# A change to a kernel

A Trainium2 kernel in raw Bass. Each change is traced through the code before it is run; then its result is given, and at the end why.

## The inputs

From the reference program:

~~~python
kernel_name = 'mk_adj_preln_d4_adj_r2_d4a346'
~~~

The reference program's inputs, by name, type and shape:

~~~text
x: float32 [4096, 128]
adj: float32 [4096, 4096]
L0_gnn_weight: float32 [128, 128]
L0_gnn_bias: float32 [128]
L1_gnn_weight: float32 [256, 128]
L2_gnn_W: float32 [128, 128]
L3_gnn_W1: float32 [128, 128]
L3_gnn_b1: float32 [128]
L3_gnn_W2: float32 [128, 128]
L3_gnn_b2: float32 [128]
~~~

## The kernel

This version passes the check below. Parts that the changes do not touch are left out, as marked.

~~~python
import numpy as np
import concourse.bass as bass
from concourse import mybir
from contextlib import ExitStack
F32, BF16, F8, I32, U32 = (mybir.dt.float32, mybir.dt.bfloat16, mybir.dt.float8e4, mybir.dt.int32,
                           mybir.dt.uint32)
ALU = mybir.AluOpType
ACT = mybir.ActivationFunctionType
AX = mybir.AxisListType.X
ts, ds = bass.ts, bass.ds
P = 128
G = 4
# ... lines 13 to 15 left out
MIN_DENOMINATOR = 1e-10
DISTANCE_EPS = 1e-10
# ... lines 18 to 23 stand in the diff
def program(nc, x, adj, w0, b0, w1, w2, w31, b31, w32, b32, out):
    N, F = x.shape
    NT = N // P
    NG = NT // G
    FE = F + 1
    FW = 3 * FE
    BPB = 512 // P
    ctx = ExitStack()
    with ctx:
        def sb(name, shape, dt):
            return ctx.enter_context(nc.sbuf_tensor(name, shape, dt))
        def sem(name):
            return ctx.enter_context(nc.semaphore(name))
        adjT_dram = nc.dram_tensor("adjT_panels", (NT, P, NT * P // 2), BF16).ap()
        feat_dram = nc.dram_tensor("pool_features", (N + 1, F), F32).ap()
        g2_dram = nc.dram_tensor("last_features", (N, F), F32).ap()
        X = sb("X", [P, NT, F], F32)
        spare = sb("partsA", [P, NT * FW], BF16)
        partsA = spare[:, :].rearrange("p (t w) -> p t w", t=NT)
        partsB = sb("partsB", [P, NT, FW], BF16)
        side = sb("side", [P, NT, F], F32)
        rows = sb("rows", [P, 2, N], F32)
        panel = sb("panel", [P, G, NT, P], F8)
# ... lines 47 to 49 left out
        gath = sb("gath", [P, 2, LIST + 8, F], F32)
        gsc = sb("gsc", [P, G, FE], F32)
        rem = sb("rem", [P, G, FE], F32)
        agg = sb("agg", [P, G, FE], F32)
        xg = sb("xg", [P, G, F], F32)
# ... lines 55 to 61 stand in the diff
        rstd = sb("rstd", [P, G], F32)
        W = {k: sb(k, [P, F], F32) for k in ("W0", "W1a", "W1b", "W2", "W31", "W32")}
        B = {k: sb(k, [P, F], F32) for k in ("b0", "b31", "b32")}
        ident = sb("ident", [P, P], F32)
# ... lines 66 to 69 left out
        block_code = sb("block_code", [P, NT, 7], BF16)
        eps_ln = sb("eps_ln", [P, 1], F32)
        eps_dist = sb("eps_dist", [P, 1], F32)
        ones_col = sb("ones_col", [P, 1], F32)
# ... lines 74 to 91 stand in the diff
        general_mask, general_cap = hT[:, 0:64], hT[:, 64:128]
        general_new, general_acc = hn[:, 0, :], hn[:, 1, :]
# ... lines 94 to 97 left out
        sqg = sb("sqg", [P, G], F32)
        sqh = sb("sqh", [P, G], F32)
# ... lines 100 to 113 stand in the diff
        SDEG = sb("SDEG", [P, NT], F32)
        SSTD = sb("SSTD", [P, NT], F32)
        D2INV = sb("D2INV", [P, NT], F32)
        sg = sb("sg", [P, G, TOP], F32)
        bank = [ctx.enter_context(nc.psum_tensor(f"bank{i}", [P, 512], F32)) for i in range(8)]
        psT, psW, psV = bank[6], bank[7], bank[5]
        sq_junk = bank[4][:, :].rearrange("p (q f) -> p q f", q=G)
        s_loaded = sem("inputs_loaded")
        s_const = sem("constants_ready")
# ... lines 123 to 132 left out
        s_gsc = sem("operand_ready")
# ... lines 134 to 142 left out
        s_code_used = sem("codes_used")
        s_list = sem("list_chain")
        s_prod = sem("product_in_psum")
        s_agg = sem("product_taken")
        s_lprod = sem("layer_product_in_psum")
        s_sum = sem("layer_product_taken")
# ... lines 149 to 155 stand in the diff
        s_gen_used = sem("general_chunk_used")
        s_gen = sem("general_chain")
        s_load = [sem(f"panel_loaded{i}") for i in range(G)]
        s_tri = sem("first_codes_in_psum")
        s_first = sem("first_chunk_ready")
        s_fp = sem("first_features_in_psum")
# ... lines 162 to 168 stand in the diff
        s_ssh = sem("h_squares_ready")
        s_nn = sem("norms_ready")
# ... lines 171 to 194 left out
        waited = {k: sem(f"{k}_has_waited") for k in ("pe", "act", "dve", "pool")}
        block = ctx.enter_context(nc.Block())
        class Count:
            def __init__(self, base):
                self.base, self.k = base, 0
            def up(self):
                self.k += 1
                return self.base + self.k
# ... lines 203 to 206 left out
        def grp(t, g):
            return t[:, ds(g * G, G)]
        def turns(eng, body, first=0):
            body(first, True)
            with eng.Fori(first + 1, NG) as g:
                body(g, False)
        @block.sync
        def _(sp):
# ... lines 215 to 217 left out
            sp.dma_start(X[:, :, :], x.rearrange("(t p) f -> p t f", p=P)).then_inc(s_loaded, 16)
            for t, a in loads:
                sp.dma_start(t[:, :], a).then_inc(s_loaded, 16)
            for k, a in (("b0", b0), ("b31", b31), ("b32", b32)):
                sp.dma_start(B[k][:, :], a.partition_broadcast(P)).then_inc(s_loaded, 16)
            sp.wait_ge(s_const, 1)
            sp.dma_start(feat_dram[N:N + 1, :], zero_row[:, :]).then_inc(s_loaded, 16)
            def load_rows(g, q, peeled):
                t = g * G + q
                if not (peeled and q < 2):
                    sp.wait_ge(s_tr, 4 * (t - 1))
                sp.dma_start(rows[:, q % 2, :], adj[ts(t, P), :]).then_inc(s_rows[q % 2], 16)
            def store_panel(g, q):
                t = g * G + q
                sp.wait_ge(s_panel, 4 * (t + 1) + 2)
                sp.dma_start(adjT_dram[ds(t, 1), :, :].rearrange("a p n -> p (a n)"),
                             panel[:, q, :, :].rearrange("p b i -> p (b i)").bitcast(BF16)).then_inc(s_stored[q], 16)
            def turn(g, peeled):
                for q in range(G):
                    load_rows(g, q, peeled)
                    if not (peeled and q == 0):
                        if q:
                            store_panel(g, q - 1)
                        else:
                            store_panel(g - 1, G - 1)
            turns(sp, turn)
            store_panel(NG - 1, G - 1)
            for q in range(G):
# ... lines 246 to 252 stand in the diff
                        m = t * (N // 64) + c
                        sp.wait_ge(s_gen_used, m + 1)
                        sp.dma_start(general_mask[:, :], adj[ts(t, P), ts(c, 64)]).then_inc(s_gen_m, 16)
                        sp.dma_start(rows[:, :, :].rearrange("p a n -> p (a n)"),
                                     feat_dram[ts(c, 64), :].rearrange("j f -> (j f)").partition_broadcast(P)
                                     ).then_inc(s_gen_f, 16)
            def load_panel(g, q):
                sp.dma_start(panel[:, q, :, :].rearrange("p b i -> p (b i)").bitcast(BF16),
                             adjT_dram[ds(g * G + q, 1), :, :].rearrange("a p n -> p (a n)")
                             ).then_inc(s_load[q], 16)
            def turn(g, peeled):
                for q in range(G):
                    if not peeled:
                        sp.wait_ge(s_tri, 8 * (g * G + q - G + 1))
                    load_panel(g, q)
            turns(sp, turn)
            for ps in range(1, 5):
                def turn(g, peeled):
                    for q in range(G):
                        if peeled and ps == 1:
                            sp.wait_ge(s_tri, 8 * (NT - G + q + 1))
                        else:
                            sp.wait_ge(s_lprod, (g + (ps - 1) * NG) * G + q - G + 1)
                        load_panel(g, q)
                turns(sp, turn)
# ... lines 278 to 284 stand in the diff
                pe.wait_ge(s_norm, n + 1)
                for q in range(G):
                    i = pe.transpose(psT[:, q * P:(q + 1) * P], hn[:, q, :], ident[:, :])
                i.then_inc(s_hTp, 1)
                pe.wait_ge(s_hT, n + 1)
                pe.wait_ge(s_gsc, m + 1)
                ws = {0: ["W0"], 1: ["W1b", "W1a"], 2: ["W2"], 3: ["W31", "W32"]}[s]
                for w, o in zip(ws, (psW, psV)):
# ... lines 293 to 298 left out
            turns(pe, lambda g, peeled: aux(0, g))
# ... lines 300 to 309 left out
            def product_chunk(g, q, c, wait_parts):
# ... lines 311 to 313 left out
                if c == 0:
                    pe.wait_ge(s_agg, t + 1)
                pe.wait_ge(s_panel, 4 * t + c // 2 + 3)
                pe.wait_ge(s_code_used, 8 * t + c + 1)
                pe.sem_inc(waited["pe"], 1)
                for b in range(BPB):
                    j = c * BPB + b
                    i = pe.matmul(bank[q % 2][:, 0:FW], panel[:, q, j, :], parts_of[0][:, j, :],
                                  start=(j == 0), stop=(j == NT - 1))
# ... lines 323 to 329 stand in the diff
                for q in range(G):
                    before = (g, q - 1) if q else (g - 1, G - 1)
                    for c in range(NT // BPB):
                        if c % 2 == 0:
                            transposes(g, q, c // 2)
                        if not (peeled and q == 0):
                            product_chunk(*before, c, peeled and q == 1)
# ... lines 337 to 344 stand in the diff
                t = g * G + q
                pe.wait_ge(s_load[q], 16 * (g + 1))
                def tri_chunk(c):
                    pe.wait_ge(s_first, 8 * t + c + 1)
                    pe.sem_inc(waited["pe"], 1)
                    i = pe.matmul(bank[2 + c % 2][:, :], tri[:, :],
                                  panel[:, q, c * BPB:(c + 1) * BPB, :].rearrange("p b i -> p (b i)"),
# ... lines 352 to 355 left out
                for c in range(NT // BPB):
                    pe.wait_ge(s_first, 8 * t + c + 3)
                    pe.wait_ge(s_fp_used, 8 * t + c + 1)
                    pe.sem_inc(waited["pe"], 1)
                    for b in range(BPB):
# ... lines 361 to 375 left out
            def product(u, g, q, ps, first_group):
                T = (g + (ps - 1) * NG) * G + q
                pe.wait_ge(s_load[q], 16 * (g + ps * NG + 1))
                pe.wait_ge(s_sum, T + 1)
                pe.sem_inc(waited["pe"], 1)
# ... lines 381 to 386 left out
            def layer(u, ps, s):
                def turn(g, peeled):
                    for q in range(G):
                        product(u, g, q, ps, peeled)
                    if not peeled and s is not None:
                        aux(s, g - 1)
# ... lines 393 to 395 left out
            pe.wait_ge(s_fp_used, 8 * NT + 2)
# ... lines 397 to 423 left out
            pe.wait_ge(s_sum, 3 * NT + 4)
            def keys(g, peeled):
                for q in range(G):
                    t = g * G + q
                    pe.wait_ge(s_zs, t + 1)
                    for c in range(8):
                        pe.wait_ge(s_keyrow, 8 * t + c + 1)
                        o = bank[c]
# ... lines 432 to 434 left out
            with pe.Fori(0, NG) as g:
                keys(g, False)
            pe.wait_ge(s_keyrow, 8 * NT + 8)
# ... lines 438 to 444 stand in the diff
                n = g + s * NG
                act.wait_ge(s_mv, n + 1)
                act.activation(std[:, :], mv[:, :, 1], ACT.Sqrt, bias=eps_ln[:, 0:1]).then_inc(s_std, 1)
            def hT_of(s, g):
                act.wait_ge(s_hTp, g + s * NG + 1)
                act.activation(hT[:, :], psT[:, :], ACT.Relu).then_inc(s_hT, 1)
            def side_of(s, g):
                act.wait_ge(s_hw, g + s * NG + 1)
                act.copy(grp(side, g), psV[:, :].rearrange("p (q f) -> p q f", q=G)).then_inc(s_side, 1)
            def split(u, g):
                m = g + u * NG
                act.wait_ge(s_gsc, m + 2)
                act.copy(part(u, g, 0), gsc[:, :, :]).then_inc(s_p0, 1)
                act.wait_ge(s_rem, m + 2)
                act.copy(part(u, g, 1), rem[:, :, :]).then_inc(s_p1, 1)
            def turn(g, peeled):
                std_of(0, g)
                hT_of(0, g)
                if not peeled:
                    split(0, g - 1)
            turns(act, turn)
            split(0, NG - 1)
            def evac_panel(g, q, first_group):
# ... lines 468 to 471 left out
                for c in range(4):
                    act.wait_ge(s_tr, 4 * t + c + 1)
                    act.sem_inc(waited["act"], 1)
# ... lines 475 to 481 left out
            def turn(g, peeled):
                for q in range(G):
                    evac_panel(g, q, peeled)
                    if q == 2 and not peeled:
                        feat_store(g - 1)
                        split(1, g - 1)
# ... lines 488 to 492 left out
            def firsts(g, q):
                t = g * G + q
                for c in range(8):
                    act.wait_ge(s_tri, 8 * t + c + 1)
                    act.sem_inc(waited["act"], 1)
                    act.activation(first[:, q % 2, c * BPB:(c + 1) * BPB, :].rearrange("p b i -> p (b i)"),
                                   bank[2 + c % 2][:, :], ACT.Relu, saturate=False).then_inc(s_first, 1)
# ... lines 500 to 506 left out
            def turn(g, peeled):
                for q in range(G):
                    firsts(g, q)
                if not peeled:
                    after(2, 1, g - 1)
                std_of(1, g)
# ... lines 513 to 527 left out
            def turn(g, peeled):
                if not peeled:
                    after(3, 2, g - 1, ball_in)
                std_of(2, g)
# ... lines 532 to 540 left out
            def turn(g, peeled):
                if not peeled:
                    after(4, 3, g - 1)
                ball_out(g)
                std_of(3, g)
            turns(act, turn)
            after(4, 3, NG - 1)
            with act.Fori(0, NG) as g:
                act.wait_ge(s_zTp, g + 1)
                act.copy(zT[:, ds(g * G * P, G * P)], psT[:, :]).then_inc(s_zT, 1)
                act.wait_ge(s_sqTp, g + 1)
                act.copy(SQT[:, ds(g * G * P, G * P)], psW[0:3, :].bitcast(BF16)[:, 0:G * P]).then_inc(s_sqT, 1)
            act.wait_ge(s_zT, NG)
            def turn(g, peeled):
                for q in range(G):
                    t = g * G + q
                    if not (peeled and q < 2):
                        act.wait_ge(s_key, 8 * (t - 1))
                    act.copy(zs[:, q % 2, :], zT[:, ts(t, P)]).then_inc(s_zs, 1)
                    act.wait_ge(s_keyused, t + 1)
                    for c in range(8):
                        act.wait_ge(s_key, 8 * t + c + 1)
                        act.copy(rows[:, q % 2, c * 512:(c + 1) * 512], bank[c][:, :]).then_inc(s_keyrow, 1)
# ... lines 564 to 570 left out
            with act.Fori(0, NG) as g:
                act.wait_ge(s_gsc, g + 5 * NG + 2)
# ... lines 573 to 576 left out
            with act.Fori(0, NG // 2) as h:
                for r in range(2):
                    g = h * 2 + r
                    act.wait_ge(s_fin, g + 1)
                    act.dma_start(out[ds(g * G * P, G * P), :].rearrange("(t p) f -> p t f", p=P),
# ... lines 582 to 585 left out
        def _(pool):
            pool.memset(zero_row[:, :], 0.0).then_inc(s_const, 1)
            pool.memset(ident[:, :], 0.0).then_inc(s_const, 1)
            pool.wait_ge(s_const, 2)
            pool.affine_select(out=ident[:, :], in_=ident[:, :], compare_op=ALU.not_equal, fill=1.0, base=0,
                               pattern=[[-1, P]], channel_multiplier=1).then_inc(s_const, 1)
            pool.iota(code_row[:, :], pattern=[[-1, P]], base=P, channel_multiplier=0,
# ... lines 593 to 598 stand in the diff
            pool.memset(ones3[:, :], 1.0)
            pool.memset(gsc[:, :, F:FE], 1.0)
            pool.memset(wide[:, :, :], 0.0).then_inc(s_const, 1)
            pool.wait_ge(s_const, 4)
            pool.tensor_copy(identb[:, :], ident[:, :]).then_inc(s_const, 1)
            pool.tensor_tensor(diag_code[:, :], ident[:, :], code_row[:, :], ALU.mult).then_inc(s_const, 1)
# ... lines 605 to 610 stand in the diff
                pool.tensor_tensor(rem[:, :, :], gsc[:, :, :], part(u, g, 0), ALU.subtract).then_inc(s_rem, 1)
# ... lines 612 to 624 stand in the diff
                pool.tensor_copy(idx_now[:, q % 2, :], IDX[:, ds(t, 1), :].rearrange("p a k -> p (a k)")
# ... lines 626 to 635 stand in the diff
                if not peeled:
                    split(2, g - 1)
            turns(pool, turn)
            split(2, NG - 1)
            for u in (3, 4):
                with pool.Fori(0, NG) as g:
                    split(u, g)
            with pool.Fori(0, NG) as g:
                split(5, g)
            pool.wait_ge(s_g2, 16 * NG)
            def last_gathers(g, q):
                t = NT + g * G + q
                pool.wait_ge(s_gath_used, t + 1)
                pool.tensor_copy(idx_now[:, q % 2, 0:TOP], TI[:, ds(g * G + q, 1), :].rearrange("p a k -> p (a k)")
                                 ).then_inc(s_idx, 1)
                pool.wait_ge(s_idx, t + 1)
                pool.sem_inc(waited["pool"], 1)
# ... lines 653 to 670 stand in the diff
                return B[k][:, :].unsqueeze(1).to_broadcast([P, G, F])
            def normalise(s, g):
# ... lines 673 to 678 left out
                dve.sem_inc(waited["dve"], 1)
# ... lines 680 to 691 left out
            def operand(s, g):
# ... lines 693 to 695 left out
                ps = psW[:, :].rearrange("p (q f) -> p q f", q=G)
                if s == 3:
                    dve.tensor_tensor(gsc[:, :, 0:F], ps, per_row(grp(DINV, g)), ALU.mult).then_inc(s_gsc, 1)
                else:
                    dve.tensor_copy(gsc[:, :, 0:F], ps).then_inc(s_gsc, 1)
            def turn(g, peeled):
                if not peeled:
                    dve.wait_ge(s_norm, g)
                    dve.wait_ge(s_hTp, g)
                dve.tensor_copy(xg[:, :, :], grp(X, g)).then_inc(s_x, 1)
                normalise(0, g)
                if not peeled:
                    operand(0, g - 1)
            turns(dve, turn)
            operand(0, NG - 1)
            def take_product(T, q):
# ... lines 712 to 733 stand in the diff
                dve.sem_inc(waited["dve"], 1)
                dve.max(listed[:, q, 0:8], rest[:, :]).then_inc(s_list, 1)
                dve.wait_ge(s_list, c.up())
                dve.scalar_tensor_tensor(rest2[:, :], rest[:, :], listed[:, q, 7:8], rest[:, :],
                                         ALU.is_lt, ALU.mult).then_inc(s_list, 1)
# ... lines 739 to 757 stand in the diff
                gsc_free(1, g)
                if isinstance(g, int) and g == 0:
# ... lines 760 to 762 left out
                dve.tensor_tensor(tmp[:, :, :], agg[:, :, 0:F], bias3("b0"), ALU.add).then_inc(s_post, 1)
                dve.wait_ge(s_post, 2 * g + 1)
                dve.wait_ge(s_y, g + 1)
                dve.tensor_scalar(gsc[:, :, 0:F], tmp[:, :, :], 0.0, None, ALU.max).then_inc(s_post, 1)
                dve.wait_ge(s_post, 2 * g + 2)
                dve.sem_inc(s_gsc, 1)
# ... lines 769 to 778 stand in the diff
            dve.tensor_reduce(missing_n[:, :], missing[:, :], axis=AX, op=ALU.add).then_inc(s_deg, 1)
# ... lines 780 to 788 stand in the diff
                with dve.Fori(0, NT) as t:
                    dve.memset(general_acc[:, :], 0.0).then_inc(s_gen, 1)
                    with dve.Fori(0, CH) as c:
# ... lines 792 to 799 left out
                        dve.tensor_tensor(feats, feats, general_cap[:, :].unsqueeze(2).to_broadcast([P, 64, F]),
                                          ALU.min).then_inc(s_gen, 1)
                        dve.wait_ge(s_gen, k + 2)
                        dve.tensor_reduce(general_new[:, :], feats.rearrange("p j f -> p f j"), axis=AX,
# ... lines 804 to 808 left out
                        dve.sem_inc(s_gen_used, 1)
                    dve.tensor_copy(wide[:, ds(t, 1), :].rearrange("p a f -> p (a f)"), general_acc[:, :]
# ... lines 811 to 814 left out
            def pooled(g, q):
                t = g * G + q
                for c in range(8):
                    dve.wait_ge(s_fp, 8 * t + c + 1)
                    dve.tensor_reduce(gath[:, q % 2, LIST + c, :],
# ... lines 820 to 828 stand in the diff
                if not peeled:
                    operand(1, g - 1)
                c = Count(2 * NG + g * 3)
                dve.wait_ge(s_gath_used, (g + 1) * G + 2)
                dve.tensor_tensor(tmp[:, :, :], tmp[:, :, :], grp(wide, g), ALU.max).then_inc(s_post, 1)
                dve.wait_ge(s_post, c.up())
                dve.tensor_tensor(tmp[:, :, :], tmp[:, :, :], per_row(grp(NOROW, g)), ALU.add).then_inc(s_post, 1)
                dve.wait_ge(s_post, c.up())
                dve.tensor_tensor(xg[:, :, :], grp(X, g), tmp[:, :, :], ALU.add).then_inc(s_x, 1)
                dve.tensor_tensor(grp(X, g), grp(X, g), tmp[:, :, :], ALU.add).then_inc(s_post, 1)
                dve.wait_ge(s_post, c.up())
                normalise(1, g)
            turns(dve, turn)
# ... lines 842 to 848 left out
            def artanh(c, x_, s_base):
# ... lines 850 to 852 left out
                dve.tensor_scalar(V[7], t_, -1.0, 1.0, ALU.mult, ALU.add).then_inc(s_hyp, 1)
# ... lines 854 to 856 left out
                dve.scalar_tensor_tensor(V[2], t_, 1.0, V[8], ALU.add, ALU.mult).then_inc(s_ratio, 1)
# ... lines 858 to 861 left out
                for k in (9, 7, 5, 3):
                    dve.scalar_tensor_tensor(V[9], V[9], 1.0 / k, t2, ALU.add, ALU.mult).then_inc(s_hyp, 1)
                    dve.wait_ge(s_hyp, c.up())
                dve.scalar_tensor_tensor(V[9], V[9], 1.0, t_, ALU.add, ALU.mult).then_inc(s_hyp, 1)
# ... lines 866 to 875 left out
                dve.tensor_tensor(V[6], V[12], V[11], ALU.add).then_inc(s_hyp, 1)
                dve.wait_ge(s_hyp, c.up())
            ISTEPS = 26
            def operand_ball(g):
# ... lines 880 to 895 left out
                dve.tensor_scalar(V[7], V[7], -1.0, 1.0, ALU.mult, ALU.add).then_inc(s_hyp, 1)
# ... lines 897 to 908 left out
                for _i in range(ISTEPS - c.k):
                    dve.sem_inc(s_hyp, 1)
                dve.tensor_tensor(gsc[:, :, 0:F], psW[:, :].rearrange("p (q f) -> p q f", q=G), per_row(V[9]),
                                  ALU.mult).then_inc(s_gsc, 1)
                dve.wait_ge(s_gsc, g + 3 * NG + 2)
            def turn(g, peeled):
                for q in range(G):
                    take_product(g * G + q, q)
                if not peeled:
                    operand_ball(g - 1)
                c = Count(5 * NG + g * 2)
                dve.wait_ge(s_sum, (g + 1) * G + 4)
                dve.wait_ge(s_side, g + 2)
                dve.tensor_tensor(tmp[:, :, :], agg[:, :, 0:F], grp(side, g), ALU.add).then_inc(s_post, 1)
                dve.wait_ge(s_post, c.up())
                dve.tensor_tensor(xg[:, :, :], grp(X, g), tmp[:, :, :], ALU.add).then_inc(s_x, 1)
                dve.tensor_tensor(grp(X, g), grp(X, g), tmp[:, :, :], ALU.add).then_inc(s_post, 1)
                dve.wait_ge(s_post, c.up())
                normalise(2, g)
                dve.wait_ge(s_norm, g + 2 * NG + 1)
                half_square(g)
# ... lines 930 to 978 left out
            def turn(g, peeled):
                for q in range(G):
                    take_product((g + NG) * G + q, q)
                if not peeled:
                    operand(3, g - 1)
                dve.wait_ge(s_sum, (g + NG + 1) * G + 4)
                ball_out(g)
                c = Count(7 * NG + g)
                dve.tensor_tensor(xg[:, :, :], grp(X, g), tmp[:, :, :], ALU.add).then_inc(s_x, 1)
                dve.tensor_tensor(grp(X, g), grp(X, g), tmp[:, :, :], ALU.add).then_inc(s_post, 1)
                dve.wait_ge(s_post, c.up())
                normalise(3, g)
            turns(dve, turn)
            operand(3, NG - 1)
            def turn(g, peeled):
                for q in range(G):
                    take_product((g + 2 * NG) * G + q, q)
                dve.wait_ge(s_sum, (g + 2 * NG + 1) * G + 4)
                if not peeled:
                    dve.wait_ge(s_zTp, g)
                    dve.wait_ge(s_sqTp, g)
                c = Count(8 * NG + g * 12)
                dve.tensor_tensor(tmp[:, :, :], agg[:, :, 0:F], per_row(grp(DINV, g)), ALU.mult).then_inc(s_post, 1)
                dve.wait_ge(s_post, c.up())
                dve.tensor_tensor(tmp[:, :, :], tmp[:, :, :], bias3("b31"), ALU.add).then_inc(s_post, 1)
                dve.wait_ge(s_post, c.up())
                dve.scalar_tensor_tensor(xg[:, :, :], tmp[:, :, :], SLOPE, tmp[:, :, :], ALU.mult, ALU.max).then_inc(s_z, 1)
                dve.wait_ge(s_z, g + 1)
                for q in range(G):
                    dve.scalar_tensor_tensor(relu_junk[:, q, :], xg[:, q, :], 1.0, xg[:, q, :], ALU.mult,
                                             ALU.mult, accum_out=sqg[:, q:q + 1]).then_inc(s_post, 1)
                    dve.wait_ge(s_post, c.up())
                dve.tensor_copy(grp(SQ, g), sqg[:, :]).then_inc(s_post, 1)
                dve.wait_ge(s_post, c.up())
                dve.tensor_scalar(sqh[:, :], sqg[:, :], -0.5, None, ALU.mult).then_inc(s_post, 1)
                dve.wait_ge(s_post, c.up())
                dve.tensor_copy(sqp[:, :, 0], sqh[:, :]).then_inc(s_post, 1)
                dve.wait_ge(s_post, c.up())
                dve.tensor_tensor(sqr[:, :], sqh[:, :], sqp[:, :, 0], ALU.subtract).then_inc(s_post, 1)
                dve.wait_ge(s_post, c.up())
                dve.tensor_copy(sqp[:, :, 1], sqr[:, :]).then_inc(s_post, 1)
                dve.wait_ge(s_post, c.up())
                dve.tensor_tensor(sqp[:, :, 2], sqr[:, :], sqp[:, :, 1], ALU.subtract).then_inc(s_post, 1)
                dve.wait_ge(s_post, c.up())
                assert c.k == 12
                dve.sem_inc(s_sqp, 1)
            turns(dve, turn)
            def turn(g, peeled):
                for q in range(G):
                    t = g * G + q
                    dve.wait_ge(s_keyrow, 8 * (t + 1) + 8)
                    dve.sem_inc(waited["dve"], 1)
                    dve.max(top_v[:, q, :], rows[:, q % 2, :]).then_inc(s_top, 1)
                    dve.wait_ge(s_top, t + 1)
                    dve.sem_inc(waited["dve"], 1)
                    dve.max_index(top_i[:, q, :], top_v[:, q, :], rows[:, q % 2, :]).then_inc(s_keyused, 1)
                dve.wait_ge(s_keyused, (g + 1) * G + 2)
                dve.tensor_copy(grp(TK, g), top_v[:, :, 0:TOP]).then_inc(s_topi, 1)
                dve.tensor_copy(grp(TI, g), top_i[:, :, 0:TOP]).then_inc(s_topi, 1)
                dve.wait_ge(s_topi, 2 * (g + 1))
            turns(dve, turn)
            sq_all = SQ[:, :].unsqueeze(2).to_broadcast([P, NT, TOP])
            dve.scalar_tensor_tensor(D2[:, :, :], TK[:, :, :], -2.0, sq_all, ALU.mult, ALU.add).then_inc(s_w, 1)
# ... lines 1042 to 1044 left out
            dve.tensor_reduce(SSUM[:, :], S[:, :, :], axis=AX, op=ALU.add).then_inc(s_w, 1)
            dve.wait_ge(s_w, 3)
            dve.tensor_tensor(SDEG[:, :], SSUM[:, :], DEG[:, :], ALU.add).then_inc(s_w, 1)
# ... lines 1048 to 1050 left out
            def turn(g, peeled):
                gsc_free(5, g)
                if not peeled:
                    dve.wait_ge(s_g2, 16 * g)
                dve.tensor_tensor(gsc[:, :, 0:F], grp(side, g), per_row(grp(D2INV, g)), ALU.mult).then_inc(s_gsc, 1)
            turns(dve, turn)
            def last(g, r, peeled):
                LS = 4 + 1 + G * (TOP - 1) + 1
                c = Count(g * 16)
                dve.tensor_copy(sg[:, :, :], grp(S, g)).then_inc(s_last, 1)
                dve.wait_ge(s_last, c.up())
                for q in range(G):
# ... lines 1063 to 1069 stand in the diff
                        dve.wait_ge(s_last, c.up())
                    dve.scalar_tensor_tensor(agg[:, q, 0:F], gath[:, q % 2, TOP - 1, :], sg[:, q, TOP - 1:TOP],
                                             agg[:, q, 0:F], ALU.mult, ALU.add).then_inc(s_gath_used, 1)
                dve.wait_ge(s_gath_used, NT + (g + 1) * G + 2)
                dve.tensor_tensor(tmp[:, :, :], agg[:, :, 0:F], per_row(grp(D2INV, g)), ALU.mult).then_inc(s_last, 1)
                dve.wait_ge(s_last, c.up())
                dve.tensor_tensor(tmp[:, :, :], tmp[:, :, :], bias3("b32"), ALU.add).then_inc(s_last, 1)
# ... lines 1077 to 1079 left out
                dve.tensor_tensor(fin[:, r, :, :], grp(X, g), tmp[:, :, :], ALU.add).then_inc(s_last, 1)
                dve.wait_ge(s_last, c.up())
                assert c.k == 16, c.k
                dve.sem_inc(s_fin, 1)
# ... lines 1084 to 1102 left out
~~~

## The check

Each version is built for the chip and then run in the instruction-level simulator with its race detector on. The run must end, and the outputs must be finite and agree with the reference within bounds. A version can fail by a data race, a semaphore race, a deadlock, NaN or inf, wrong values, a read of memory that it has not written, or a refusal by the build. The simulator fills memory that was never written with NaN and refuses most reads of bytes that still belong to an earlier tile.

## Change 1, to the kernel above

~~~diff
--- before.py
+++ after.py
@@ -18,6 +18,8 @@
 SLOPE = 0.1
 TOP = 4
 LIST = 16
+BASE = 8
+MORE = (9, 10, 11, 12, 14, 16)
 FLT_MAX = float(np.finfo(np.float32).max)
 BALL_CLIP = float(np.float32(1.0) - np.float32(BALL_EPS))
 ARTANH_CLIP = float(0.5 * np.log((1.0 + BALL_CLIP) / (1.0 - BALL_CLIP)))
@@ -55,7 +57,6 @@
         hn = sb("hn", [P, G, F], F32)
         hT = sb("hT", [P, G * P], F32)
         tmp = sb("tmp", [P, G, F], F32)
-        relu_junk = sb("relu_junk", [P, G, F], BF16)
         st = sb("st", [P, G, nc.vector.BN_STATS_DIM], F32)
         mv = sb("mv", [P, G, nc.vector.BN_AGGR_DIM], F32)
         std = sb("std", [P, G], F32)
@@ -74,18 +75,24 @@
         ones3 = sb("ones3", [3, P], BF16)
         zero_row = sb("zero_row", [1, F], F32)
         cand = sb("cand", [P, NT, 8], F32)
+        relu_junk = cand[:, :, :].rearrange("p b k -> p (b k)").bitcast(BF16).rearrange("p (q f) -> p q f", q=G)
         rest = sb("rest", [P, NT * 7], F32)
         rest2 = sb("rest2", [P, NT * 7], F32)
         listed = sb("listed", [P, G, LIST], F32)
         found = sb("found", [P, G, NT + LIST], F32)
-        found_n = sb("found_n", [P, G], F32)
         IDX = sb("IDX", [P, NT, LIST], I32)
         idx_now = sb("idx_now", [P, 2, LIST], I32)
         DEG = sb("DEG", [P, NT], F32)
         FOUND = sb("FOUND", [P, NT], F32)
         missing = sb("missing", [P, NT], F32)
         missing_n = sb("missing_n", [P, 1], F32)
-        flag = sb("flag", [1, 1], I32)
+        LISTN = sb("LISTN", [P, NT], F32)
+        list_idx = sb("list_idx", [P, G, LIST], I32)
+        level = sb("level", [NT, 3, len(MORE)], F32)
+        longest = sb("longest", [NT, 2], F32)
+        upto = sb("upto", [NT, NT], F32)
+        parity = sb("parity", [NT, NT], I32)
+        control = sb("control", [1, 1 + 2 * NT], I32)
         NOROW = sb("NOROW", [P, NT], F32)
         DSTD = sb("DSTD", [P, NT], F32)
         DINV = sb("DINV", [P, NT], F32)
@@ -100,14 +107,15 @@
         sqr = sb("sqr", [P, G], F32)
         sqp = sb("sqp", [P, G, 3], BF16)
         SQT = first[0:3, :, :, :].bitcast(BF16).rearrange("p a b i -> p (a b i)")
-        top_v = sb("top_v", [P, G, 8], F32)
-        top_i = sb("top_i", [P, G, 8], U32)
         D2 = rest[:, 0:NT * TOP].rearrange("p (t k) -> p t k", k=TOP)
         D2c = rest2[:, 0:NT * TOP].rearrange("p (t k) -> p t k", k=TOP)
         DR = cand[:, :, 0:TOP]
         at = 4 * P + 4 * G * F
         TK, TI, S = (spare[:, at + k * 2 * NT * TOP:at + (k + 1) * 2 * NT * TOP].bitcast(dt)
                      .rearrange("p (t k) -> p t k", k=TOP) for k, dt in ((0, F32), (1, I32), (2, F32)))
+        at += 6 * NT * TOP
+        top_v, top_i = (spare[:, at + k * 16 * G:at + (k + 1) * 16 * G].bitcast(dt)
+                        .rearrange("p (q k) -> p q k", k=8) for k, dt in ((0, F32), (1, U32)))
         zs = spare[:, 0:4 * P].bitcast(F32).rearrange("p (r c) -> p r c", r=2)
         fin = spare[:, 4 * P:4 * P + 4 * G * F].bitcast(F32).rearrange("p (r q f) -> p r q f", r=2, q=G)
         SSUM = sb("SSUM", [P, NT], F32)
@@ -149,7 +157,13 @@
         s_post = sem("post_chain")
         s_feat = sem("features_stored")
         s_deg = sem("degree_chain")
-        s_missing = sem("missing_in_psum")
+        s_found = sem("lists_counted")
+        s_upto = sem("slot_sums_ready")
+        s_counted = sem("list_counts_ready")
+        s_list_idx = sem("list_indices_chain")
+        s_listT = sem("list_counts_transposed")
+        s_long = sem("longest_chain")
+        s_missing = sem("control_in_psum")
         s_flag = sem("flag_ready")
         s_gen_m = sem("general_mask_loaded")
         s_gen_f = sem("general_features_loaded")
@@ -162,7 +176,9 @@
         s_fp_used = sem("first_features_taken")
         s_idx = sem("indices_staged")
         s_gath = [sem(f"rows_gathered{i}") for i in range(2)]
+        s_gath2 = [sem(f"nearest_gathered{i}") for i in range(2)]
         s_gath_used = sem("gathered_used")
+        s_max = sem("maxima_taken")
         s_y = sem("pooled_ready")
         s_hyp = sem("ball_chain")
         s_ssm = sem("mx_squares_ready")
@@ -246,7 +262,7 @@
                 sp.wait_ge(s_stored[q], 16 * NG)
             sp.wait_ge(s_feat, 16 * NG)
             sp.wait_ge(s_flag, 1)
-            short = sp.value_load(flag[0:1, 0:1], min_val=0, max_val=1 << 24)
+            short = sp.value_load(control[0:1, 0:1], min_val=0, max_val=1 << 24)
             with sp.If(short > 0):
                 with sp.Fori(0, NT) as t:
                     with sp.Fori(0, N // 64) as c:
@@ -278,7 +294,7 @@
             sp.wait_ge(s_g2, 16 * NG)
         @block.tensor
         def _(pe):
-            pe.wait_ge(s_const, 7)
+            pe.wait_ge(s_const, 8)
             pe.wait_ge(s_loaded, 16 * 11)
             def aux(s, g):
                 n, m = g + s * NG, g + SPLIT_OF_PREP[s] * NG
@@ -323,7 +339,7 @@
                 if c == NT // BPB - 1:
                     i.then_inc(s_prod, 1)
                 for b in range(BPB):
-                    i = pe.matmul(bank[4 + c % 2][:, b * P:(b + 1) * P], panel[:, q, c * BPB + b, :],
+                    i = pe.matmul(bank[4 + c % 4][:, b * P:(b + 1) * P], panel[:, q, c * BPB + b, :],
                                   diag_code[:, :], start=True, stop=True)
                 i.then_inc(s_code, 1)
             def turn(g, peeled):
@@ -337,8 +353,15 @@
             turns(pe, turn)
             for c in range(NT // BPB):
                 product_chunk(NG - 1, G - 1, c, False)
+            pe.wait_ge(s_code_used, 8 * NT + 4)
+            pe.wait_ge(s_counted, 2 * NG)
+            pe.transpose(psW[0:NT, 0:P], LISTN[:, :], ident[:, :]).then_inc(s_listT, 1)
             pe.wait_ge(s_deg, 3)
-            pe.matmul(psT[0:1, 0:1], missing_n[:, 0:1], ones_col[:, 0:1], start=True, stop=True
+            pe.wait_ge(s_long, 5)
+            pe.wait_ge(s_upto, 3)
+            pe.matmul(psT[0:1, 0:1], missing_n[:, 0:1], ones_col[:, 0:1], start=True, stop=True)
+            pe.matmul(psT[0:1, 1:1 + NT], longest[:, 0:1], ident[0:NT, 0:NT], start=True, stop=True)
+            pe.matmul(psT[0:1, 1 + NT:1 + 2 * NT], longest[:, 1:2], upto[:, :], start=True, stop=True
                       ).then_inc(s_missing, 1)
             pparts = parts_of[1]
             def firsts(g, q, peeled):
@@ -438,7 +461,7 @@
             layer(5, 4, None)
         @block.scalar
         def _(act):
-            act.wait_ge(s_const, 7)
+            act.wait_ge(s_const, 8)
             for s, k in ((s_panel, 2), (s_first, 2), (s_side, 1), (s_keyrow, 8)):
                 act.sem_inc(s, k)
             def std_of(s, g):
@@ -593,6 +616,7 @@
                       allow_small_or_imprecise_dtypes=True)
             pool.iota(block_code[:, :, :], pattern=[[-P, NT], [0, 7]], base=N - P, channel_multiplier=0,
                       allow_small_or_imprecise_dtypes=True)
+            pool.iota(parity[:, :], pattern=[[1, NT]], base=0, channel_multiplier=1)
             pool.memset(eps_ln[:, :], LN_EPS)
             pool.memset(eps_dist[:, :], DISTANCE_EPS)
             pool.memset(ones_col[:, :], 1.0)
@@ -605,6 +629,11 @@
             pool.affine_select(out=tri[:, :], in_=ident[:, :], compare_op=ALU.is_ge, fill=-1.0, base=0,
                                pattern=[[-1, P]], channel_multiplier=1).then_inc(s_const, 1)
             pool.sem_inc(s_rem, 1)
+            pool.sem_inc(s_found, 1)
+            for k, (k0, k1) in enumerate(zip((BASE,) + MORE, MORE)):
+                pool.memset(level[:, 0, k:k + 1], float(k0))
+                pool.memset(level[:, 1, k:k + 1], float(k1 - k0))
+            pool.memset(gath[:, :, BASE:LIST, :], 0.0).then_inc(s_const, 1)
             def split(u, g):
                 m = g + u * NG
                 pool.wait_ge(s_p0, m + 1)
@@ -612,13 +641,34 @@
                 pool.wait_ge(s_p1, m + 1)
                 pool.tensor_tensor(part(u, g, 2), rem[:, :, :], part(u, g, 1), ALU.subtract).then_inc(s_parts, 1)
                 pool.wait_ge(s_parts, m + 1)
+            pool.wait_ge(s_upto, 2)
+            pool.affine_select(out=upto[:, :], in_=upto[:, :], compare_op=ALU.is_ge, fill=0.0, base=0,
+                               pattern=[[1, NT]], channel_multiplier=-1).then_inc(s_upto, 1)
             with pool.Fori(0, NG) as g:
                 split(0, g)
-            with pool.Fori(0, NG) as g:
-                split(1, g)
+            def count_lists(g, q):
+                t = g * G + q
+                pool.wait_ge(s_list, 5 * (t + 1))
+                pool.sem_inc(waited["pool"], 1)
+                pool.tensor_scalar(found[:, q, 0:NT], cand[:, :, 0], 0.0, None, ALU.is_gt)
+                pool.tensor_scalar(found[:, q, NT:NT + LIST], listed[:, q, :], 0.0, None, ALU.is_gt).then_inc(s_found, 1)
+            def turn(g, peeled):
+                if not peeled:
+                    pool.wait_ge(s_counted, 2 * g)
+                for q in range(G):
+                    count_lists(g, q)
+                    if q == 2 and not peeled:
+                        split(1, g - 1)
+                pool.tensor_scalar(list_idx[:, :, :], listed[:, :, :], -1.0, float(N), ALU.mult, ALU.add
+                                   ).then_inc(s_list_idx, 1)
+                pool.wait_ge(s_list_idx, 2 * g + 1)
+                pool.tensor_copy(grp(IDX, g), list_idx[:, :, :]).then_inc(s_list_idx, 1)
+                pool.wait_ge(s_list_idx, 2 * g + 2)
+            turns(pool, turn)
+            split(1, NG - 1)
             pool.wait_ge(s_feat, 16 * NG)
             pool.wait_ge(s_loaded, 16 * 11)
-            pool.wait_ge(s_list, 8 * NT + 2 * NG)
+            pool.wait_ge(s_flag, 1)
             def gathers(g, q):
                 t = g * G + q
                 pool.wait_ge(s_gath_used, t + 1)
@@ -626,10 +676,17 @@
                                  ).then_inc(s_idx, 1)
                 pool.wait_ge(s_idx, t + 1)
                 pool.sem_inc(waited["pool"], 1)
-                for k in range(LIST):
+                for k in range(BASE):
                     pool.indirect_dma_start(gath[:, q % 2, k, :], None, feat_dram,
                                             bass.IndirectOffsetOnAxis(idx_now[:, q % 2, k:k + 1], axis=0)
                                             ).then_inc(s_gath[q % 2], 16)
+                longest_list = pool.value_load(control[0:1, ds(t + 1, 1)], min_val=0, max_val=LIST)
+                for k0, k1 in zip((BASE,) + MORE, MORE):
+                    with pool.If(longest_list > k0):
+                        for k in range(k0, k1):
+                            pool.indirect_dma_start(gath[:, q % 2, k, :], None, feat_dram,
+                                                    bass.IndirectOffsetOnAxis(idx_now[:, q % 2, k:k + 1], axis=0)
+                                                    ).then_inc(s_gath[q % 2], 16)
             def turn(g, peeled):
                 for q in range(G):
                     gathers(g, q)
@@ -653,18 +710,21 @@
                 for k in range(TOP):
                     pool.indirect_dma_start(gath[:, q % 2, k, :], None, g2_dram,
                                             bass.IndirectOffsetOnAxis(idx_now[:, q % 2, k:k + 1], axis=0)
-                                            ).then_inc(s_gath[q % 2], 16)
+                                            ).then_inc(s_gath2[q % 2], 16)
             with pool.Fori(0, NG) as g:
                 for q in range(G):
                     last_gathers(g, q)
         @block.vector
         def _(dve):
             V = [t[:, :] for t in v]
-            dve.wait_ge(s_const, 7)
+            dve.wait_ge(s_const, 8)
             dve.wait_ge(s_loaded, 16 * 11)
-            for s, k in ((s_gsc, 1), (s_agg, 2), (s_sum, 4), (s_code_used, 2), (s_fp_used, 2), (s_gath_used, 2),
+            for s, k in ((s_gsc, 1), (s_agg, 2), (s_sum, 4), (s_code_used, 4), (s_fp_used, 2), (s_gath_used, 2),
                          (s_keyused, 2), (s_gen_used, 1)):
                 dve.sem_inc(s, k)
+            dve.tensor_scalar(parity[:, :], parity[:, :], 1, None, ALU.bitwise_and).then_inc(s_upto, 1)
+            dve.wait_ge(s_upto, 1)
+            dve.tensor_scalar(upto[:, :], parity[:, :], -16.0, 16.0, ALU.mult, ALU.add).then_inc(s_upto, 1)
             def per_row(t2, width=F):
                 return t2.unsqueeze(2).to_broadcast([P, G, width])
             def bias3(k):
@@ -712,22 +772,24 @@
                 dve.wait_ge(s_lprod, T + 1)
                 dve.tensor_reduce(agg[:, q, :], bank[q][:, 0:FW].rearrange("p (k f) -> p f k", k=3),
                                   axis=AX, op=ALU.add).then_inc(s_sum, 1)
-            LSTEPS = 8
+            LSTEPS = 5
             def lists(g, q):
                 t = g * G + q
-                c = Count(t * LSTEPS + g * 2)
+                c = Count(t * LSTEPS)
+                dve.wait_ge(s_found, t + 1)
                 for ch in range(NT // BPB):
                     dve.wait_ge(s_code, 8 * t + ch + 1)
                     dve.sem_inc(waited["dve"], 1)
                     for b in range(BPB):
-                        i = dve.max(cand[:, ch * BPB + b, :], bank[4 + ch % 2][:, b * P:(b + 1) * P])
+                        i = dve.max(cand[:, ch * BPB + b, :], bank[4 + ch % 4][:, b * P:(b + 1) * P])
                     i.then_inc(s_code_used, 1)
                 dve.wait_ge(s_prod, t + 1)
                 dve.tensor_reduce(agg[:, q, :], bank[q % 2][:, 0:FW].rearrange("p (k f) -> p f k", k=3),
                                   axis=AX, op=ALU.add).then_inc(s_agg, 1)
-                dve.wait_ge(s_code_used, 8 * (t + 1) + 2)
+                dve.wait_ge(s_code_used, 8 * (t + 1) + 4)
                 r3 = rest[:, :].rearrange("p (b k) -> p b k", k=7)
-                dve.scalar_tensor_tensor(r3, cand[:, :, 1:8], 0.0, block_code[:, :, :], ALU.is_gt, ALU.mult).then_inc(s_list, 1)
+                dve.scalar_tensor_tensor(r3, cand[:, :, 1:8], 0.0, block_code[:, :, :], ALU.is_gt, ALU.mult
+                                         ).then_inc(s_list, 1)
                 dve.wait_ge(s_list, c.up())
                 dve.tensor_tensor(r3, r3, cand[:, :, 1:8], ALU.add).then_inc(s_list, 1)
                 dve.wait_ge(s_list, c.up())
@@ -739,19 +801,6 @@
                 dve.wait_ge(s_list, c.up())
                 dve.sem_inc(waited["dve"], 1)
                 dve.max(listed[:, q, 8:16], rest2[:, :]).then_inc(s_list, 1)
-                dve.wait_ge(s_list, c.up())
-                dve.tensor_scalar(found[:, q, 0:NT], cand[:, :, 0], 0.0, None, ALU.is_gt).then_inc(s_list, 1)
-                dve.wait_ge(s_list, c.up())
-                dve.tensor_scalar(found[:, q, NT:NT + LIST], listed[:, q, :], 0.0, None, ALU.is_gt).then_inc(s_list, 1)
-                dve.wait_ge(s_list, c.up())
-                dve.tensor_reduce(found_n[:, q:q + 1], found[:, q, :], axis=AX, op=ALU.add).then_inc(s_list, 1)
-                dve.wait_ge(s_list, c.up())
-            def lists_out(g):
-                c = Count((g * G + G) * LSTEPS + g * 2)
-                dve.tensor_scalar(grp(IDX, g), listed[:, :, :], -1.0, float(N), ALU.mult, ALU.add).then_inc(s_list, 1)
-                dve.wait_ge(s_list, c.up())
-                dve.tensor_copy(grp(FOUND, g), found_n[:, :]).then_inc(s_list, 1)
-                dve.wait_ge(s_list, c.up())
             def layer0_out(g):
                 dve.wait_ge(s_agg, (g + 1) * G + 2)
                 dve.tensor_copy(grp(DEG, g), agg[:, :, F]).then_inc(s_y, 1)
@@ -769,10 +818,26 @@
             def turn(g, peeled):
                 for q in range(G):
                     lists(g, q)
-                lists_out(g)
                 layer0_out(g)
+                dve.wait_ge(s_found, (g + 1) * G + 1)
+                dve.sem_inc(waited["dve"], 1)
+                dve.tensor_reduce(grp(FOUND, g), found[:, :, :], axis=AX, op=ALU.add).then_inc(s_counted, 1)
+                dve.tensor_reduce(grp(LISTN, g), found[:, :, NT:NT + LIST], axis=AX, op=ALU.add
+                                  ).then_inc(s_counted, 1)
             turns(dve, turn)
             dve.wait_ge(s_y, NG)
+            dve.wait_ge(s_counted, 2 * NG)
+            dve.wait_ge(s_listT, 1)
+            dve.tensor_reduce(longest[:, 0:1], psW[0:NT, 0:P], axis=AX, op=ALU.max).then_inc(s_long, 1)
+            dve.wait_ge(s_long, 1)
+            dve.tensor_tensor(level[:, 2, :], longest[:, 0:1].to_broadcast([NT, len(MORE)]), level[:, 0, :],
+                              ALU.is_gt).then_inc(s_long, 1)
+            dve.wait_ge(s_long, 2)
+            dve.tensor_tensor(level[:, 2, :], level[:, 2, :], level[:, 1, :], ALU.mult).then_inc(s_long, 1)
+            dve.wait_ge(s_long, 3)
+            dve.tensor_reduce(longest[:, 1:2], level[:, 2, :], axis=AX, op=ALU.add).then_inc(s_long, 1)
+            dve.wait_ge(s_long, 4)
+            dve.tensor_scalar(longest[:, 1:2], longest[:, 1:2], float(BASE), None, ALU.add).then_inc(s_long, 1)
             dve.tensor_tensor(missing[:, :], DEG[:, :], FOUND[:, :], ALU.subtract).then_inc(s_deg, 1)
             dve.tensor_scalar(NOROW[:, :], DEG[:, :], 0.0, -FLT_MAX, ALU.is_equal, ALU.mult).then_inc(s_deg, 1)
             dve.wait_ge(s_deg, 2)
@@ -780,9 +845,9 @@
             dve.wait_ge(s_sstd, 1)
             dve.reciprocal(DINV[:, :], DSTD[:, :]).then_inc(s_deg, 1)
             dve.wait_ge(s_missing, 1)
-            dve.tensor_copy(flag[0:1, 0:1], psT[0:1, 0:1]).then_inc(s_flag, 1)
+            dve.tensor_copy(control[:, :], psT[0:1, 0:1 + 2 * NT]).then_inc(s_flag, 1)
             dve.wait_ge(s_flag, 1)
-            short = dve.value_load(flag[0:1, 0:1], min_val=0, max_val=1 << 24)
+            short = dve.value_load(control[0:1, 0:1], min_val=0, max_val=1 << 24)
             with dve.If(short > 0):
                 CH = N // 64
                 feats = rows[:, :, :].rearrange("p a (j f) -> p (a j) f", f=F)
@@ -820,9 +885,12 @@
                                       bank[c % 2][:, :].rearrange("p (b f) -> p f b", b=BPB),
                                       axis=AX, op=ALU.max).then_inc(s_fp_used, 1)
                 dve.wait_ge(s_fp_used, 8 * (t + 1) + 2)
-                dve.wait_ge(s_gath[q % 2], 16 * LIST * (g * 2 + q // 2 + 1))
+                gathered = dve.value_load(control[0:1, ds(t + 1 + NT, 1)], min_val=16 * BASE, max_val=16 * LIST * NT)
+                dve.wait_ge(s_gath[q % 2], gathered)
                 dve.tensor_reduce(tmp[:, q, :], gath[:, q % 2, :, :].rearrange("p k f -> p f k"), axis=AX,
-                                  op=ALU.max).then_inc(s_gath_used, 1)
+                                  op=ALU.max).then_inc(s_max, 1)
+                dve.wait_ge(s_max, t + 1)
+                dve.memset(gath[:, q % 2, BASE:LIST, :], 0.0).then_inc(s_gath_used, 1)
             def turn(g, peeled):
                 for q in range(G):
                     pooled(g, q)
@@ -1063,7 +1131,7 @@
                     t = g * G + q
                     take_product((g + 3 * NG) * G + q, q)
                     dve.wait_ge(s_sum, (g + 3 * NG) * G + q + 5)
-                    dve.wait_ge(s_gath[q % 2], 16 * LIST * NG * 2 + 16 * TOP * (g * 2 + q // 2 + 1))
+                    dve.wait_ge(s_gath2[q % 2], 16 * TOP * (g * 2 + q // 2 + 1))
                     for k in range(TOP - 1):
                         dve.scalar_tensor_tensor(agg[:, q, 0:F], gath[:, q % 2, k, :], sg[:, q, k:k + 1],
                                                  agg[:, q, 0:F], ALU.mult, ALU.add).then_inc(s_last, 1)
~~~

### Trace

1. Hunks in order.
- Constants: BASE=8, MORE with six levels.
- `relu_junk` becomes a view of `cand`. `found_n` and `flag` go. LISTN, `list_idx`, `level`, `longest`, `upto`, `parity` and `control` arrive.
- `top_v`/`top_i` become views of `spare`.
- New semaphores: s_found, s_upto, s_counted, s_list_idx, s_listT, s_long, s_gath2, s_max.
- SP: the value load reads `control`.
- PE: s_const 8; codes go to `bank[4 + c % 4]`, that is banks 4 to 7; a LISTN transpose into psW; three matmuls into psT.
- ACT: s_const 8.
- Pool: iota, memsets, select on `upto`; `count_lists`; `split(1, g-1)` moves inside the counting loop; gathers become conditional.
- DVE: seeds, `lists` with five steps, counting reductions, level arithmetic, a register-valued wait, and s_gath2 for the last gathers.

2. Shapes. `product_chunk` waits on `4 * t + c // 2 + 3` and `keys` has eight 512-column chunks, so NT is 32, NG 8 and BPB 4. A transpose of `hn[:, q, :]` onto all 128 partitions of `psT` gives F=128. `cand` holds 32*8*4 = 1024 bytes per partition, and `relu_junk` needs 4*128*2 = 1024. The rearrangement fits. Its printed use comes after list building, on DVE, once Pool's counts have been taken through s_counted.

3. Do codes in banks 6 and 7 meet leftover reads of psT and psW? At t=0, c=3, bank 7 needs s_code_used>=4, met at once by the seed. DVE's `operand(0, NG - 1)` reads bank 7. PE first waits at c=0 for s_panel>=3, whose seed is 2, so one panel evacuation must have occurred. ACT evacuates only after `split(0, NG - 1)`, which waits for the last gsc. That line orders the bank 7 read. Bank 6 is covered by PE's own s_hT wait in `aux`.

4. Code ring: chunk n waits for n+1 with seed 4, so chunk n-4 has been consumed. DVE's final 8(t+1)+4 covers all eight chunks of its tile. Before the LISTN transpose, PE waits for 260 = 4+256. The counts agree.

5. Control values. `level` has starts 8,9,10,11,12,14 and differences 1,1,1,1,2,2. A longest list of 13 gives 8+1+1+1+1+2 = 14, matching the Pool branches through (12,14). `upto` is 16 where k+t is even and t>=k, so the matmul gives 16 times the running total per slot. The last gathers moved to s_gath2, so nothing else counts on s_gath. The three psT matmuls use disjoint columns. The PSUM page of the Trainium skill says a starting matmul clears bits, not data, and none accumulates afterwards, so they coexist. `upto` is ordered by s_upto 1, 2, 3; `level` by s_const 8.

6. `found` and `cand` reuse. s_found is seeded with 1. `lists` waits for t+1, so Pool has counted t-1 before `cand` is overwritten. Pool waits for s_counted 2g before refilling `found`. Both of those close.

7. `listed` has another Pool reader: `pool.tensor_scalar(list_idx[:, :, :], listed[:, :, :], ...)`, after `count_lists(g, 3)`. Can DVE begin overwriting first? At t=4, DVE needs s_found>=5, met when count 3 ends, before the `list_idx` operation is known complete. It then writes `listed[:, 0, 0:8]`. No DVE wait names s_list_idx; the next Pool-dependent wait, s_found>=6 at t=5, comes after that write. The printed lines leave this read and write unordered. In time, Pool's short operation has 32 DVE maxima as a head start, so whether it overlaps depends on the schedule.

8. The relocated split adds a cross-engine dependency. Take g=1. Pool runs `count_lists(1, 2)` first, t=6, with `pool.wait_ge(s_list, 5 * (t + 1))`, that is 35, and only then `split(1, 0)`. DVE reaches 35 only after finishing `lists(1, 2)`, which needs s_code>=8*6+8 = 56, all eight code chunks of t=6.

9. Where does PE make those chunks? In its turn g=1, q=3: `before` is (1,2), and for each even c it issues `transposes(g, q, c // 2)` before the product chunk. So the order is transposes (1,3,0), products 0 and 1, transposes (1,3,1), products 2 and 3, transposes (1,3,2), product 4. Product 4 of t=6 cannot precede the third transpose chunk of t=7.

10. What does the third transpose chunk need? Its body is left out. The printed evidence is the s_panel seed of 2, four evacuations per panel, and `store_panel` waiting for 4(t+1)+2. Products hold banks 0 and 1, codes now hold 4 to 7, so banks 2 and 3 remain: a two-slot ring matching the seed. Chunk 2 of t=7 therefore needs chunk 0 of t=7 evacuated, s_panel>=31.

11. Can ACT evacuate it? ACT's turn is `evac_panel(g, q, peeled)`, then at q==2 and not peeled `feat_store(g - 1)` and `split(1, g - 1)`. After t=6, 28 evacuations plus seed 2 give s_panel=30. ACT then enters `split(1, 0)`, m=8, copies part 0 and executes `act.wait_ge(s_rem, m + 2)`, 10. Pool's seed 1 and the eight rems of split 0 give 9. The tenth is the rem operation of Pool's `split(1, 0)`.

12. The cycle: ACT waits for s_rem 10 from Pool; Pool waits for s_list 35 from DVE; DVE waits for codes 5 to 8 of t=6 from PE; PE waits for s_panel 31 from ACT's `evac_panel(1, 3)`. Could the peeled turn escape? At g=0 there is no split, so it runs through; g=1 is the first trip with it. Could Pool have produced that rem earlier? Before the change Pool ran `split(1, g)` in a loop free of list waits. Now `count_lists(g, 2)` stands in front of it. No printed line breaks the cycle.

13. Remaining places, briefly. `top_v` starts after TK, TI and S in `spare`: at = 512+2048+768 = 3328 elements, and 128 more stay within 32*387 = 12384. The memset of gath's columns 8 to 15 waits for s_max, so it follows the reduction, and its s_gath_used increment releases the slot to Pool.

14. Weighing. The `listed` overlap of step 7 is a missing order met at t=4, which a strict ordering detector could report earlier. The cycle of step 12 holds on every schedule, its one unseen link being the transpose wait, pinned by the seed and the banks left. The forecast is that the run stops in group 1 with ACT, Pool, DVE and PE waiting on each other.

Verdict before the run: it deadlocks (chance of passing: 7 in 100).

### Result

The version failed with a data race.

~~~text
RaceCondition: Single-core race (core 0)
WRITE(listed) without proper synchronization with prior op READ(listed) which is Pool instruction #59, but this WRITE is only synchronized with Pool instructions through #58.
Prior Instruction I-5915 :  PL TensorScalarPtr out=[dt.int32@list_idx_set:[[64, 128], [1, 64]]] in=[dt.float32@listed_set:[[64, 128], [1, 64]], -1, 4096] op0=AluOpType.mult reverse0=False op1=AluOpType.add reverse1=False apply_transpose=False is_tensor_scalar_addr=False is_scalar_tensor_tensor=False is_tensor_tensor_scan=False negate_second_output=False  update:S[list_indices_chain]++1
Current Instruction I-7444 : DVE Max out=[dt.float32@listed_set:[[64, 128], [1, 8]]] in=[dt.float32@rest_set:[[224, 128], [1, 224]]]  update:S[list_chain]++1
~~~

## Trying a fix

Step 7 found this race: Pool #59, I-5915, reads `listed` into `list_idx`, and the `DVE Max` I-7444 overwrites `listed`, synchronized only through #58, the second count. A wait on `s_list_idx` before each later group must order them. Step 12's cycle, likely real and hidden behind it, is mended too.

~~~diff
--- before.py
+++ after.py
@@ -658,5 +658,5 @@
                 for q in range(G):
                     count_lists(g, q)
-                    if q == 2 and not peeled:
+                    if q == 1 and not peeled:
                         split(1, g - 1)
                 pool.tensor_scalar(list_idx[:, :, :], listed[:, :, :], -1.0, float(N), ALU.mult, ALU.add
@@ -817,4 +817,6 @@
                 dve.sem_inc(s_gsc, 1)
             def turn(g, peeled):
+                if not peeled:
+                    dve.wait_ge(s_list_idx, 2 * g)
                 for q in range(G):
                     lists(g, q)
~~~

Groups before g add 2g to `s_list_idx`, so the wait covers both Pool operations and cannot block on group g. Pool's split now follows `count_lists(g, 1)`, whose codes PE issues without evacuations of panel (g, 3); `count_lists(g, 0)` still frees DVE first, so ACT reaches its split. Left-out waits in `transposes`, `feat_store` and `gsc_free` remain unseen, and later phases with register-valued waits are untested. A pass is more likely than not. Chance of passing: 80 in 100.

The patched version passed the check.

The race is gone and the run reached its end, though not on a chip. The patch cures the fault; DVE gives up starting a group during Pool's index conversion, and 2g also waits for the copy. The quoted "the second count" is wrong for #58: it is likely the second `tensor_scalar` of the fourth count. The split's move was not run alone, so the cycle stays unproven; its case rests partly on left-out transpose waits.

## Why change 1 failed

Of the other engine's own instructions, a wait on its semaphore covers at most the one whose increment meets it and those before it. The message states the deciding rule: a write must be synchronised with the prior read itself. `s_found` closes with the fourth count of a group, and the conversion to `list_idx` follows that.

Before the change, DVE itself read `listed` for IDX in `lists_out`, followed by `dve.wait_ge(s_list, c.up())`. Moving that read to Pool removed the protection.

The Trainium skill's architecture page calls unsynchronised concurrent access a real hazard. Still, 32 maxima and new codes precede the write while Pool's short read directly follows its count, so whether a chip would show damage from this pair is unclear (not run).

The trace in hindsight. Step 7 found this very pair. Step 14 lost it by ranking: "The cycle of step 12 holds on every schedule" was put above the race because step 7 had said "whether it overlaps depends on the schedule". The check judges by synchronisation reached, not by overlap in time, so the missing order is just as certain. It also comes first in program order: the overwrite is at t=4, while the cycle needs `count_lists(1, 2)` at t=6. Both numbers stood on the page.

The cycle's counts recount correctly (35, 56, 31, 10 against 9), though its transpose wait is left out and no run shows it. The patched version does not have it: with `if q == 1 and not peeled:` Pool waits only for t=5, whose codes PE makes beside panel (1,2), which ACT evacuates before `split(1, 0)`.

To carry over. When a read of a reused buffer moves to another engine, check that the overwriting engine's wait covers the last such read, not merely an earlier read on that engine. Under a race detector, rank an unordered pair by where it is met, not by the chance of overlap.
